# A change to a kernel

A Trainium2 kernel in raw Bass. Each change is traced through the code before it is run; then its result is given, and at the end why.

## The inputs

From the reference program:

~~~python
kernel_name = 'mk_gnn_resnorm_d2_gnn_r32_3a46ba'
~~~

The reference program's inputs, by name, type and shape:

~~~text
x: float32 [50000, 160]
src: int32 [25000]
dst: int32 [25000]
edge_attr_16: float32 [25000, 16]
edge_attr_4: float32 [25000, 4]
edge_attr_64: float32 [25000, 64]
node_vec1: float32 [50000, 1]
L0_gnn_lin1_ws: float32 [64, 64]
L0_gnn_lin1_wv: float32 [32, 32]
L0_gnn_fc_w1: float32 [64, 64]
L0_gnn_fc_w2: float32 [64, 224]
L0_gnn_sc_ws: float32 [64, 96]
L0_gnn_sc_wv: float32 [32, 32]
L0_gnn_lin2_ws: float32 [96, 96]
L0_gnn_lin2_wv: float32 [128, 32]
L1_gnn_Wfc1: float32 [16, 64]
L1_gnn_Wfc2: float32 [64, 192]
L1_gnn_Wsc0: float32 [64, 64]
L1_gnn_Wsc1: float32 [32, 32]
L1_gnn_Wl1_0: float32 [64, 64]
L1_gnn_Wl1_1: float32 [32, 32]
L1_gnn_Wl2_s: float32 [96, 64]
L1_gnn_Wl2_v: float32 [96, 32]
L1_gnn_Wa: float32 [96, 1]
~~~

## The kernel

This version passes the check below. Parts that the changes do not touch are left out, as marked.

~~~python
import math
import numpy as np
import concourse.bass as bass
from concourse import mybir
from contextlib import ExitStack
F32 = mybir.dt.float32
I32 = mybir.dt.int32
ALU = mybir.AluOpType
ACT = mybir.ActivationFunctionType
P = 128
N, E = 50000, 25000
S, V = 64, 32
D = S + 3 * V
M = S + 2 * V
PAIR = 2 * P
NP = -(-E // PAIR)
T = 4
GROUP = T * P
NG = -(-N // GROUP)
N_PAD = NG * GROUP
ROWS = N_PAD + PAIR
H = 64
EPS = 1e-5
WARM = [6, 6]
LAYERS = [
# ... lines 26 to 28 left out
def wait_count(eng, sem, n):
    if not isinstance(n, int) or n > 0:
        eng.wait_ge(sem, n)
def run_stages(eng, base, count, depth, stages):
    assert (count - depth) % 4 == 0
    for k in range(base, base + depth):
        for lag, f in stages:
            if k - lag >= base:
                f(k - lag, k - lag - base, (k - lag) % 4)
    with eng.Fori(base + depth, base + count - 3, 4) as i:
        for r in range(4):
            for lag, f in stages:
                f(i + (r - lag), i + (r - lag - base), (base + depth + r - lag) % 4)
    for k in range(base + count, base + count + depth):
        for lag, f in stages:
            if k - lag < base + count:
                f(k - lag, k - lag - base, (k - lag) % 4)
def landed(j, turn, ring, per=16):
    return (j - turn) * (per // ring) + per
def stored(n, turn):
    return 16 * len(range(turn, n, 4))
def program(nc, A, out):
    ctx = ExitStack()
    with ctx:
        def sb(name, shape, dt=F32):
            return ctx.enter_context(nc.sbuf_tensor(name, shape, dt))
        def two(name, shape, dt=F32):
            return [sb(f"{name}{u}", shape, dt) for u in range(2)] * 2
        def four(name, shape, dt=F32):
            return [sb(f"{name}{u}", shape, dt) for u in range(4)]
        def sem(name):
            return ctx.enter_context(nc.semaphore(name))
        def sem2(name):
            return [sem(f"{name}{u}") for u in range(2)] * 2
        def sem4(name):
            return [sem(f"{name}{u}") for u in range(4)]
        def dram(name, shape):
            return nc.dram_tensor(name, shape, F32, kind="Internal").ap()
        x1_rows = dram("x1_rows", (N_PAD, D))
        table = [dram(f"table{l}", (ROWS, LAYERS[l]["ROW"])) for l in range(2)]
        ident = sb("ident", [P, P])
# ... lines 70 to 79 left out
        earlier = sb("earlier", [P, PAIR])
        spare_row = sb("spare_row", [P, NP, 2])
        spare_i = sb("spare_i", [P, NP, 2], I32)
        minus_half = sb("minus_half", [P, T])
        quarter = sb("quarter", [P, T])
        dst_all = sb("dst_all", [P, NP * 2], I32)
        attr_all = sb("attr_all", [P, NP * 2, 6])
        ea_all = sb("ea_all", [P, NP * 2, 6])
# ... lines 88 to 111 left out
        is_later = two("is_later", [P, 2])
        step = two("step", [P, 2])
        junk = sb("junk", [P, 3 * P])
        xT = four("xT", [M, GROUP])
        zT = four("zT", [T * V, P])
        x1g = four("x1g", [P, T, D])
        x1z = two("x1z", [P, T, V])
        tab = four("tab", [P, T, 192])
        gate = two("gate", [P, T, 96])
        res = four("res", [P, T, D])
        stats = two("stats", [P, T, 6])
        mean2, apart, squares, apart2, var_in, var_e, neg_mean = [
            sb(n, [P, T]) for n in ("mean2", "apart", "squares", "apart2", "var_in", "var_e", "neg_mean")]
        rstd = four("rstd", [P, T])
        shift = four("shift", [P, T])
        y = four("y", [P, T, D])
        small = two("small", [P, T, 4])
        W1 = LAYERS[1]["ROW"]
        tab1 = [t_[:, :, :].rearrange("p t c -> p (t c)")[:, 0:T * W1].rearrange("p (t c) -> p t c", c=W1) for t_ in tab]
        ps = ctx.enter_context(nc.psum_tensor("ps", [P, 8 * 512], F32))
        def bank(b, n=512):
            return ps[:, b * 512:b * 512 + n]
        xgT_ps = bank(0, 384).rearrange("p (k e) -> p k e", k=3)
# ... lines 135 to 137 left out
        midT_ps = bank(4, 768).rearrange("p (k e) -> p k e", k=6)
        o_ps = [bank(6, 2 * (L["SO"] + 128)).rearrange("p (t c) -> p t c", t=2) for L in LAYERS]
        sum_ps = [bank(7, 2 * L["ROW"]).rearrange("p (t c) -> p t c", t=2) for L in LAYERS]
        n0_ps = [ps[:, u * 1024:(u + 1) * 1024].rearrange("p (b c) -> p b c", b=2)[:, :, 0:384]
                 .rearrange("p b (t c) -> p b t c", t=2) for u in range(2)]
        x0_ps = [bank(4 + 2 * u).rearrange("p (t c) -> p t c", t=T) for u in range(2)]
        z0_ps = [bank(5 + 2 * u, T * V).rearrange("p (t c) -> p t c", t=T) for u in range(2)]
        x1T_ps = [bank(2 * u) for u in range(2)]
        z1T_ps = [bank(2 * u + 1, P) for u in range(2)]
        n1_ps = [ps[:, (2 + u) * 1024:(3 + u) * 1024].rearrange("p (b c) -> p b c", b=2)[:, :, 0:2 * D]
                 .rearrange("p b (t c) -> p b t c", t=2) for u in range(2)]
        n0_ps, x0_ps, z0_ps, x1T_ps, z1T_ps, n1_ps = [b * 2 for b in (n0_ps, x0_ps, z0_ps, x1T_ps, z1T_ps, n1_ps)]
        s_w = sem("weights_loaded")
        s_all = sem("edge_arrays_loaded")
        s_fill = sem("weights_cleared")
# ... lines 153 to 193 left out
        s_nxT = sem4("turned_x_loaded")
        s_nx = sem4("node_inputs_loaded")
        s_z1 = sem("self_connection_added")
        s_nT = sem("nodes_turned")
        s_nTsb = sem("nodes_turned_copied")
        s_np = sem("self_connection_done")
        s_xb = sem("x_turned_back")
        s_added = sem("table_row_added")
        s_scgate = sem("gates_scaled")
        s_gate = sem("gates_ready")
        s_f = sem("gated_ready")
        s_res = sem("residual_ready")
        s_bn = sem("stats_ready")
        s_p1, s_p2, s_p3, s_p4 = [sem(f"variance_step{n}") for n in range(4)]
        s_rstd = sem("rstd_ready")
        s_shift = sem("shift_ready")
        s_y = sem("y_ready")
        s_store = sem4("y_stored")
        s_q1 = sem("count_step1")
        s_q2 = sem("count_step2")
        s_q3 = sem("count_step3")
# ... lines 215 to 217 left out
        for l, (w1, w2, l1s, l1v, scs, scv) in enumerate([
                ("L0_gnn_fc_w1", "L0_gnn_fc_w2", "L0_gnn_lin1_ws", "L0_gnn_lin1_wv", "L0_gnn_sc_ws", "L0_gnn_sc_wv"),
                ("L1_gnn_Wfc1", "L1_gnn_Wfc2", "L1_gnn_Wl1_0", "L1_gnn_Wl1_1", "L1_gnn_Wsc0", "L1_gnn_Wsc1")]):
            R = LAYERS[l]["R"]
# ... lines 222 to 224 left out
            SG = LAYERS[l]["SG"]
# ... lines 226 to 243 left out
        for l, w in ((0, wv), (1, wv1)):
            SO = LAYERS[l]["SO"]
# ... lines 246 to 258 left out
        for l in range(2):
            SG = LAYERS[l]["SG"]
# ... lines 261 to 267 left out
        def _(sp):
            sp.dma_start(dst_all[:, :], A["dst_col"]).then_inc(s_all, 16)
            sp.dma_start(attr_all[:, :, :].rearrange("p a b -> p (a b)"), A["attr6"]).then_inc(s_all, 16)
            sp.dma_start(a_all[:, :, :].rearrange("p g t -> p (g t)"), A["a_node"]).then_inc(s_all, 16)
            sp.wait_ge(s_fill, 1)
            for dst, src in loads:
                sp.dma_start(dst, src).then_inc(s_w, 16)
            for l in range(2):
                base = l * NP
                def load_src(j, m, u):
                    wait_count(sp, s_gather[u], landed(j - 4, u, 4, 32))
                    sp.dma_start(src_i[u][:, :], A["src_col"][bass.ds(m, 1)].rearrange("a p t -> p (a t)")).then_inc(s_src[u], 16)
                def load_attr(j, m, u):
                    wait_count(sp, s_hid, j - 3)
                    R2 = 2 * LAYERS[l]["R"]
                    sp.dma_start(attrT[u][0:R2, :], A[f"attrT{l}"][bass.ds(m, 1)].rearrange("a k e -> k (a e)")).then_inc(s_attr[u], 16)
                def load_dst_row(j, m, u):
                    wait_count(sp, s_same, j - 3)
                    sp.dma_start(dst_row[u][:, :], A["dst_row"][bass.ds(m, 1), :].partition_broadcast(P)).then_inc(s_drow[u], 16)
                def clear_table1(j, m, u):
                    sp.dma_start(table[1][bass.ds(m * GROUP, GROUP), :].rearrange("(p t) c -> p (t c)", t=T),
                                 zeros[:, 0:T * LAYERS[1]["ROW"]]).then_inc(s_zero[1], 16)
                assert NP == NG
                run_stages(sp, base, NP, 10, [(0, load_src), (0, load_attr), (4, load_dst_row)] + [(4, clear_table1)] * (l == 0))
                W = LAYERS[l]["ROW"]
                def load_turned(g, m, u):
                    wait_count(sp, s_xb, g - 3)
                    sp.dma_start(xT[u][:, :], A["xT"][bass.ds(m, 1)].rearrange("a k n -> k (a n)")).then_inc(s_nxT[u], 16)
                    sp.dma_start(zT[u][:, :], A["zT"][bass.ds(m, 1)].rearrange("a k n -> k (a n)")).then_inc(s_nxT[u], 16)
                def load_x1(g, m, u):
                    wait_count(sp, s_z1, g - 3 - NG)
                    sp.sem_inc(s_sptick, 1)
                    sp.dma_start(x1g[u][:, :, :].rearrange("p t c -> p (t c)"),
                                 x1_rows[bass.ds(m * GROUP, GROUP), :].rearrange("(p t) c -> p (t c)", t=T)).then_inc(s_nxT[u], 32)
                def load_table(g, m, u):
                    if isinstance(m, int) and m == 0:
                        for v in range(2):
                            sp.wait_ge(s_scat[v], (l + 1) * NP * 16)
                    wait_count(sp, s_res, g - 3)
                    sp.sem_inc(s_sptick, 1)
                    sp.dma_start(tab[u][:, :, :].rearrange("p t c -> p (t c)")[:, 0:T * W],
                                 table[l][bass.ds(m * GROUP, GROUP), :].rearrange("(p t) c -> p (t c)", t=T)).then_inc(s_nx[u], 16)
                if l == 0:
                    run_stages(sp, 0, NG, 10, [(0, load_turned), (2, load_table)])
                    sp.dma_start(table[1][N_PAD:ROWS, :].rearrange("(p t) c -> p (t c)", p=P),
                                 zeros[:, 0:2 * LAYERS[1]["ROW"]]).then_inc(s_zero[1], 16)
                else:
                    for u in range(4):
                        sp.wait_ge(s_store[u], stored(NG, u))
                    run_stages(sp, NG, NG, 10, [(0, load_x1), (2, load_table)])
            for u in range(4):
                sp.wait_ge(s_store[u], stored(2 * NG, u))
        @block.gpsimd
        def _(pool):
            nc.gpsimd.memset(ident[:, :], 0.0)
            nc.gpsimd.memset(earlier[:, :], 1.0)
            nc.gpsimd.memset(minus_half[:, :], -0.5)
            nc.gpsimd.memset(quarter[:, :], 0.25)
            nc.gpsimd.iota(spare_i[:, :, :], pattern=[[0, NP], [P, 2]], base=N_PAD, channel_multiplier=1).then_inc(s_step, 1)
            pool.wait_ge(s_step, 1)
            nc.gpsimd.affine_select(out=ident[:, :], in_=ident[:, :], compare_op=ALU.not_equal, fill=1.0,
                                    base=0, pattern=[[-1, P]], channel_multiplier=1)
# ... lines 330 to 332 left out
            for l in range(2):
                rows, width = (A["x_rows"], D + 1) if l == 0 else (x1_rows, D)
                def gather(j, m, u):
                    wait_count(pool, s_xgT, j - 3)
                    if l == 0:
                        wait_count(pool, s_ea, j - 3)
                    pool.wait_ge(s_src[u], landed(j, u, 4))
                    pool.sem_inc(s_ptick, 1)
                    for t in range(2):
                        pool.indirect_dma_start(
                            out=xg[u][:, t, 0:width], out_offset=None, in_=rows,
                            in_offset=bass.IndirectOffsetOnAxis(ap=src_i[u][:, t:t + 1], axis=0)).then_inc(s_gather[u], 16)
                def scatter(j, m, u):
                    wait_count(pool, s_sumsb, j + 1)
                    wait_count(pool, s_row, j + 1)
                    wait_count(pool, s_scat[(u + 1) % 2], landed(j - 1, (u + 1) % 2, 2, 32))
                    if isinstance(j, int) and j == l * NP:
                        pool.wait_ge(s_zero[l], 16 * (25 if l == 0 else NG + 1))
                    pool.sem_inc(s_ptick, 1)
                    W = LAYERS[l]["ROW"]
                    for t in range(2):
                        pool.indirect_dma_start(
                            out=table[l], out_offset=bass.IndirectOffsetOnAxis(ap=row_i[u][:, t:t + 1], axis=0),
                            in_=sums[u][:, t, 0:W], in_offset=None, compute_op=ALU.add).then_inc(s_scat[u], 16)
                if l == 1:
                    for u in range(4):
                        pool.wait_ge(s_store[u], stored(NG, u))
                run_stages(pool, l * NP, NP, 10, [(0, gather), (7, scatter)])
                def powers(g, m, u):
                    st = stats[u]
                    tt, ts = nc.gpsimd.tensor_tensor, nc.gpsimd.tensor_scalar
                    pool.wait_ge(s_bn, g + 1)
                    wait_count(pool, s_y, g - 3)
                    tt(mean2[:, :], st[:, :, 1], st[:, :, 4], ALU.add)
                    tt(apart[:, :], st[:, :, 1], st[:, :, 4], ALU.subtract)
                    tt(squares[:, :], st[:, :, 2], st[:, :, 5], ALU.add).then_inc(s_p1, 1)
                    pool.wait_ge(s_p1, g + 1)
                    tt(apart2[:, :], apart[:, :], apart[:, :], ALU.mult)
                    ts(neg_mean[:, :], mean2[:, :], -0.5, None, ALU.mult)
                    ts(var_in[:, :], squares[:, :], 1.0 / D, EPS, ALU.mult, ALU.add).then_inc(s_p2, 1)
                    pool.wait_ge(s_p2, g + 1)
                    tt(apart2[:, :], apart2[:, :], quarter[:, :], ALU.mult).then_inc(s_p3, 1)
                    pool.wait_ge(s_p3, g + 1)
                    tt(var_e[:, :], var_in[:, :], apart2[:, :], ALU.add).then_inc(s_p4, 1)
                    pool.wait_ge(s_p4, g + 1)
                    tt(rstd[u][:, :], var_e[:, :], minus_half[:, :], ALU.pow).then_inc(s_rstd, 1)
                    pool.wait_ge(s_rstd, g + 1)
                    tt(shift[u][:, :], neg_mean[:, :], rstd[u][:, :], ALU.mult).then_inc(s_shift, 1)
                def factor(g, m, u):
                    tt = nc.gpsimd.tensor_tensor
                    tb, q = tab1[u], small[u]
                    pool.wait_ge(s_q2, g + 1 - NG)
                    a_of = a_all[:, bass.ds(m, 1), :].rearrange("p g t -> p (g t)")
                    tt(q[:, :, 1], a_of, q[:, :, 1], ALU.mult).then_inc(s_q3, 1)
                    pool.wait_ge(s_q3, g + 1 - NG)
                    tt(q[:, :, 2], q[:, :, 1], tb[:, :, 0], ALU.mult).then_inc(s_q4, 1)
                    pool.wait_ge(s_q4, g + 1 - NG)
                    tt(q[:, :, 3], q[:, :, 2], q[:, :, 1], ALU.mult).then_inc(s_q5, 1)
                def scale_gates(g, m, u):
                    pool.wait_ge(s_gate, g + 1)
                    a = a_all[:, bass.ds(m, 1), :].rearrange("p g t -> p (g t)").unsqueeze(2).to_broadcast([P, T, 96])
                    nc.gpsimd.tensor_tensor(gate[u][:, :, :], gate[u][:, :, :], a, ALU.mult).then_inc(s_scgate, 1)
                if l == 0:
                    run_stages(pool, 0, NG, 10, [(0, scale_gates), (3, powers)])
                else:
                    run_stages(pool, NG, NG, 6, [(0, factor), (1, powers)])
        @block.tensor
        def _(pe):
            mm, turn = nc.tensor.matmul, nc.tensor.transpose
            pe.wait_ge(s_scaled, 1)
            pe.wait_ge(s_pconst, 1)
            for l in range(2):
                L = LAYERS[l]
                SO, R2 = L["SO"], 2 * L["R"]
                def turn_x(j, m, u):
                    pe.wait_ge(s_gather[u], landed(j, u, 4, 32))
                    pe.wait_ge(s_xz, j + 1)
                    wait_count(pe, s_xgTsb, j)
                    for t in range(2):
                        turn(xgT_ps[:, t, :], xg[u][:, t, 0:M], ident[:, :])
                    turn(xgT_ps[0:2 * V, 2, :], xz[u][:, :, :], ident[:, :]).then_inc(s_xgT, 1)
                def hidden(j, m, u):
                    pe.wait_ge(s_attr[u], landed(j, u, 4))
                    wait_count(pe, s_hidsb, j)
                    mm(hidT_ps, fc1[l][0:R2, :], attrT[u][0:R2, :], start=True, stop=True).then_inc(s_hid, 1)
                def first_map(j, m, u):
                    pe.wait_ge(s_xgTsb, j + 1)
                    wait_count(pe, s_hs, j)
                    pe.wait_ge(s_hidsb, j + 1)
                    for t in range(2):
                        mm(h_ps[:, t, 0:M], xgT[u][:, t, :], lin1_m[l][:, :], start=True, stop=True)
                    mm(h_ps[:, :, M:D], xgT[u][0:2 * V, 2, :], lin1_z[l][:, :], start=True, stop=True).then_inc(s_h, 1)
                def edge_weights(j, m, u):
                    wait_count(pe, s_mid, j)
                    for t in range(2):
                        q = slice(t * H, (t + 1) * H)
                        last = mm(w_ps[l][:, t, :], hidT[u][q, :], fc2[l][q, :], start=True, stop=True)
                    last.then_inc(s_wd, 1)
                def turn_mid(j, m, u):
                    pe.wait_ge(s_mid, j + 1)
                    wait_count(pe, s_midTsb, j)
                    for c in range(2):
                        for t in range(2):
                            last = turn(midT_ps[:, 2 * c + t, :], mid[u][:, t, c * P:(c + 1) * P], ident[:, :])
                    if L["cross"]:
                        for t in range(2):
                            last = turn(midT_ps[0:96, 4 + t, :], mid[u][:, t, 256:352], ident[:, :])
                    last.then_inc(s_midT, 1)
# ... lines 441 to 453 left out
                def sum_pair(j, m, u):
                    pe.wait_ge(s_ms, j + 1)
                    pe.wait_ge(s_mv, j + 1)
                    pe.wait_ge(s_same, j + 1)
                    wait_count(pe, s_sumsb, j)
                    mm(sum_ps[l][:, 0, :], same0[u][:, :], msg[l][u][:, 0, :], start=True, stop=False)
                    mm(sum_ps[l][:, 0, :], same1[u][:, 0:P], msg[l][u][:, 1, :], start=False, stop=True)
                    mm(sum_ps[l][:, 1, :], same1[u][:, P:PAIR], msg[l][u][:, 1, :], start=True, stop=True).then_inc(s_sum, 1)
                if l == 1:
                    pe.wait_ge(s_res, NG)
                run_stages(pe, l * NP, NP, 10, [(1, first_map), (0, hidden), (1, edge_weights), (0, turn_x),
                                                (3, second_map), (2, turn_mid), (5, sum_pair)])
                def self_connection(o, z, u, w_m, w_z):
                    for t in range(T):
                        mm(o[:, t // 2, t % 2, 0:z], xT[u][:, t * P:(t + 1) * P], w_m[:, :], start=True, stop=True)
                    for b in range(2):
                        last = mm(o[:, b, :, z:z + V], zT[u][:, :], w_z[:, b * 2 * V:(b + 1) * 2 * V], start=True, stop=True)
                    last.then_inc(s_np, 1)
                def nodes0(g, m, u):
                    pe.wait_ge(s_nxT[u], landed(g, u, 4, 32))
                    wait_count(pe, s_added, g - 1)
                    self_connection(n0_ps[u], 160, u, self_m[0], self_z[0])
                def turn_back(g, m, u):
                    wait_count(pe, s_res, g - 1)
                    for t in range(T):
                        turn(x0_ps[u][:, t, :], xT[u][:, t * P:(t + 1) * P], ident[:, :])
                    turn(z0_ps[u].rearrange("p t c -> p (t c)"), zT[u][:, :], ident[:, :]).then_inc(s_xb, 1)
                def turn1(g, m, u):
                    pe.wait_ge(s_nxT[u], landed(g, u, 4, 32))
                    pe.wait_ge(s_xz, g + 1 + 2 * NP - NG)
                    wait_count(pe, s_nTsb, g - 1 - NG)
                    for t in range(T):
                        turn(x1T_ps[u][:, t * P:(t + 1) * P], x1g[u][:, t, 0:M], ident[:, :])
                    turn(z1T_ps[u], x1z[u][:, :, :], ident[:, :]).then_inc(s_nT, 1)
                def nodes1(g, m, u):
                    pe.wait_ge(s_nTsb, g + 1 - NG)
                    wait_count(pe, s_z1, g - 1 - NG)
                    self_connection(n1_ps[u], M, u, self_m[1], self_z[1])
                pe.wait_ge(s_sumsb, (l + 1) * NP)
                for _ in range(WARM[l]):
                    mm(ps[:, 0:512], ident[:, :], zeros[:, 0:512], start=True, stop=True)
                if l == 0:
                    run_stages(pe, 0, NG, 6, [(0, nodes0), (1, turn_back)])
                else:
                    run_stages(pe, NG, NG, 6, [(0, turn1), (1, nodes1)])
        @block.scalar
        def _(act):
# ... lines 501 to 507 left out
            for l in range(2):
                L = LAYERS[l]
                SO, W = L["SO"], L["ROW"]
                def copy_h(j, m, u):
                    act.wait_ge(s_h, j + 1)
                    if not (isinstance(j, int) and j == (l + 1) * NP - 1):
                        act.wait_ge(s_hid, j + 2)
                    wait_count(act, s_mid, j - 1)
                    copy(hs[u][:, :, 0:D], h_ps[:, :, :])
                    copy(hs[u][:, :, D:D + 2 * V], h_ps[:, :, S:S + 2 * V]).then_inc(s_hs, 1)
                def hidden_act(j, m, u):
                    act.wait_ge(s_hid, j + 1)
                    wait_count(act, s_wd, j - 1)
                    nc.scalar.activation(hidT[u][:, :], hidT_ps, ACT.Silu).then_inc(s_hidsb, 1)
                def copy_z(j, m, u):
                    act.wait_ge(s_gather[u], landed(j, u, 4, 32))
                    wait_count(act, s_xgT, j - 1)
                    copy(xz[u][:, :, :], xg[u][:, :, M:D]).then_inc(s_xz, 1)
                def copy_xT(j, m, u):
                    act.wait_ge(s_xgT, j + 1)
                    wait_count(act, s_h, j - 1)
                    copy(xgT[u][:, 0:2, :], xgT_ps[:, 0:2, :])
                    copy(xgT[u][0:2 * V, 2, :], xgT_ps[0:2 * V, 2, :]).then_inc(s_xgTsb, 1)
                def copy_message(j, m, u):
                    act.wait_ge(s_o, j + 1)
                    wait_count(act, s_sum, j - 1)
                    copy(msg[l][u][:, :, 0:SO], o_ps[l][:, :, 0:SO]).then_inc(s_ms, 1)
                def copy_midT(j, m, u):
                    act.wait_ge(s_midT, j + 1)
                    wait_count(act, s_o, j - 1)
                    last = copy(midT[u][:, 0:4, :], midT_ps[:, 0:4, :])
                    if L["cross"]:
                        last = copy(midT[u][0:96, 4:6, :], midT_ps[0:96, 4:6, :])
                    last.then_inc(s_midTsb, 1)
                def copy_sums(j, m, u):
                    act.wait_ge(s_sum, j + 1)
                    wait_count(act, s_scat[u], landed(j - 2, u % 2, 2, 32))
                    copy(sums[u][:, :, 0:W], sum_ps[l][:, :, :]).then_inc(s_sumsb, 1)
                run_stages(act, l * NP, NP, 10, [(0, copy_z), (1, copy_h), (0, hidden_act), (0, copy_xT),
                                                 (3, copy_message), (2, copy_midT), (5, copy_sums)])
                def gates(g, m, u):
                    act.wait_ge(s_added, g + 1)
                    wait_count(act, s_f, g - 1)
                    for t in range(T):
                        a = a_all[:, bass.ds(m, 1), t:t + 1].rearrange("p g t -> p (g t)")
                        last = nc.scalar.activation(gate[u][:, t, :], tab[u][:, t, 0:96], ACT.Sigmoid, scale=a)
                    last.then_inc(s_gate, 1)
                def copy_z1(g, m, u):
                    act.wait_ge(s_nxT[u], landed(g, u, 4, 32))
                    wait_count(act, s_nT, g - 1 - NG)
                    copy(x1z[u][:, :, :], x1g[u][:, :, M:D]).then_inc(s_xz, 1)
                def copy_nT(g, m, u):
                    act.wait_ge(s_nT, g + 1 - NG)
                    wait_count(act, s_np, g - 1)
                    copy(xT[u][:, :], x1T_ps[u])
                    copy(zT[u][:, :], z1T_ps[u]).then_inc(s_nTsb, 1)
                def normalise(g, m, u):
                    act.wait_ge(s_shift, g + 1)
                    wait_count(act, s_store[u], landed(g - 4, u, 4))
                    for t in range(T):
                        last = nc.scalar.activation(y[u][:, t, :], res[u][:, t, :], ACT.Identity,
                                                    scale=rstd[u][:, t:t + 1], bias=shift[u][:, t:t + 1])
                    last.then_inc(s_y, 1)
                def store(g, m, u):
                    act.wait_ge(s_y, g + 1)
                    act.sem_inc(s_atick, 1)
                    to = x1_rows if l == 0 else out
                    act.dma_start(to[bass.ds(m * GROUP, GROUP), :].rearrange("(p t) c -> p (t c)", t=T),
                                  y[u][:, :, :].rearrange("p t c -> p (t c)")).then_inc(s_store[u], 16)
                run_stages(act, l * NG, NG, 10, ([(0, gates)] if l == 0 else [(0, copy_z1), (1, copy_nT)]) + [(5, store), (4, normalise)])
        @block.vector
        def _(dve):
# ... lines 580 to 596 left out
            def planes(ap):
                return ap.rearrange("p t (i c) -> p t i c", c=V)
            for l in range(2):
                L = LAYERS[l]
                SO = L["SO"]
                def scale_attr(j, m, u):
                    dve.wait_ge(s_gather[u], landed(j, u, 4, 32))
                    at = bass.ds(m * 2, 2)
                    a = xg[u][:, :, D:D + 1].to_broadcast([P, 2, 6])
                    tt(ea_all[:, at, :], attr_all[:, at, :], a, ALU.mult).then_inc(s_ea, 1)
# ... lines 607 to 613 left out
                    def comp(k):
                        return ea_all[:, bass.ds(m * 2, 2), k:k + 3].unsqueeze(3).to_broadcast([P, 2, 3, V])
                    def e0(t):
                        return ea_all[:, bass.ds(m * 2 + t, 1), 0:1].rearrange("p a b -> p (a b)")
# ... lines 618 to 642 left out
                def message_vectors(j, m, u):
                    dve.wait_ge(s_ms, j + 1)
                    wait_count(dve, s_sum, j - 1)
                    e1 = ea_all[:, bass.ds(m * 2, 2), 1:4].unsqueeze(3).to_broadcast([P, 2, 3, V])
                    p32 = o_ps[l][:, :, SO + 3 * V:SO + 4 * V].unsqueeze(2).to_broadcast([P, 2, 3, V])
                    tt(planes(pe1[u][:, :, :]), p32, e1, ALU.mult).then_inc(s_pe1, 1)
                def message_sum(j, m, u):
                    dve.wait_ge(s_pe1, j + 1)
                    tt(msg[l][u][:, :, SO:SO + 3 * V], pe1[u][:, :, :], o_ps[l][:, :, SO:SO + 3 * V], ALU.add).then_inc(s_mv, 1)
                def compare(j, m, u):
                    dve.wait_ge(s_drow[u], landed(j, u, 4))
                    wait_count(dve, s_sum, j - 1)
                    def dst(t):
                        return dst_f[:, bass.ds(m * 2 + t, 1)]
                    nc.vector.tensor_scalar(same0[u][:, :], dst_row[u][:, 0:P], dst(0), None, ALU.is_equal)
                    nc.vector.tensor_scalar(same1[u][:, :], dst_row[u][:, :], dst(1), None, ALU.is_equal).then_inc(s_same, 1)
                def mark_later(j, m, u):
                    dve.wait_ge(s_same, j + 1)
                    dve.sem_inc(s_dtick, 1)
                    ttr = nc.vector.tensor_tensor_reduce
                    ttr(out=junk[:, 0:P], in0=same0[u][:, :], in1=earlier[:, P:PAIR], scale=1.0, scalar=0.0,
                        op0=ALU.mult, op1=ALU.max, accum_out=is_later[u][:, 0:1])
                    ttr(out=junk[:, P:], in0=same1[u][:, :], in1=earlier[:, :], scale=1.0, scalar=0.0,
                        op0=ALU.mult, op1=ALU.max, accum_out=is_later[u][:, 1:2]).then_inc(s_later, 1)
                def step_rows(j, m, u):
                    dve.wait_ge(s_later, j + 1)
                    tt(step[u][:, :], is_later[u][:, :], to_spare[:, bass.ds(m * 2, 2)], ALU.mult).then_inc(s_stepd, 1)
                def choose_rows(j, m, u):
                    wait_count(dve, s_scat[u], landed(j - 2, u % 2, 2, 32))
                    at = bass.ds(m * 2, 2)
                    if l == 0:
                        dve.wait_ge(s_stepd, j + 1)
                        tt(row_i[u][:, :], step[u][:, :], dst_f[:, at], ALU.add)
                        tt(row_all[:, at], step[u][:, :], dst_f[:, at], ALU.add).then_inc(s_row, 1)
                    else:
                        nc.vector.tensor_copy(row_i[u][:, :], row_all[:, at]).then_inc(s_row, 1)
# ... lines 679 to 682 left out
                else:
                    run_stages(dve, NP, NP, 10, [
                        (4, message_vectors), (4, compare), (4, message_sum), (1, products), (5, choose_rows)])
                def add_table(g, m, u):
                    dve.wait_ge(s_np, g + 1)
                    dve.wait_ge(s_nx[u], landed(g, u, 4))
                    t4 = tab[u][:, :, :].rearrange("p (b t) c -> p b t c", b=2)
                    tt(t4, n0_ps[u], t4, ALU.add).then_inc(s_added, 1)
                def gated0(g, m, u):
                    dve.wait_ge(s_scgate, g + 1)
                    wait_count(dve, s_y, g - 3)
                    tt(res[u][:, :, 0:S], tab[u][:, :, 0:S], gate[u][:, :, 0:S], ALU.mult)
                    tt(planes(res[u][:, :, S:D]), planes(tab[u][:, :, 96:192]),
                       gate[u][:, :, S:96].unsqueeze(2).to_broadcast([P, T, 3, V]), ALU.mult).then_inc(s_f, 1)
                def residual0(g, m, u):
                    dve.wait_ge(s_f, g + 1)
                    dve.wait_ge(s_xb, g + 1)
                    tt(res[u][:, :, 0:M], res[u][:, :, 0:M], x0_ps[u], ALU.add)
                    tt(res[u][:, :, M:D], res[u][:, :, M:D], z0_ps[u], ALU.add).then_inc(s_res, 1)
                def residual1(g, m, u):
                    tb, q = tab1[u], small[u]
                    dve.wait_ge(s_nx[u], landed(g, u, 4))
                    wait_count(dve, s_res, g - 1)
                    nc.vector.tensor_scalar(q[:, :, 0], tb[:, :, 161], 1.0, None, ALU.max).then_inc(s_q1, 1)
                    dve.wait_ge(s_np, g + 1)
                    wait_count(dve, s_y, g - 3)
                    def self_connection(t):
                        a = a_all[:, bass.ds(m, 1), t:t + 1].rearrange("p g t -> p (g t)")
                        return stt(res[u][:, t, :], n1_ps[u][:, t // 2, t % 2, :], a, x1g[u][:, t, :], ALU.mult, ALU.add)
                    self_connection(0)
                    dve.wait_ge(s_q1, g + 1 - NG)
                    nc.vector.reciprocal(q[:, :, 1], q[:, :, 0]).then_inc(s_q2, 1)
                    for t in range(1, T):
                        last = self_connection(t)
                    last.then_inc(s_z1, 1)
                def table_row1(g, m, u):
                    dve.wait_ge(s_z1, g + 1 - NG)
                    dve.wait_ge(s_q5, g + 1 - NG)
                    for t in range(T):
                        last = stt(res[u][:, t, :], tab1[u][:, t, 1:161], small[u][:, t, 3:4], res[u][:, t, :], ALU.mult, ALU.add)
                    last.then_inc(s_res, 1)
                def stats_of(g, m, u):
                    dve.wait_ge(s_res, g + 1)
                    wait_count(dve, s_shift, g - 1)
                    for t in range(T):
                        last = nc.vector.bn_stats(stats[u][:, t, :], res[u][:, t, :])
                    last.then_inc(s_bn, 1)
                if l == 0:
                    run_stages(dve, 0, NG, 6, [(2, gated0), (0, add_table), (2, residual0), (3, stats_of)])
                else:
                    run_stages(dve, NG, NG, 6, [(0, residual1), (1, stats_of), (0, table_row1)])
_WEIGHTS = [
# ... lines 735 to 737 left out
def kernel(**inputs):
# ... lines 739 to 745 left out
    turned = padded.reshape(NG, P, T, D).transpose(0, 3, 2, 1).reshape(NG, D, GROUP)
    a_node = np.zeros(N_PAD, a.dtype)
    a_node[:N] = a[:, 0]
    def edges(v, fill=0):
        p = np.full((NP * PAIR,) + v.shape[1:], fill, v.dtype)
        p[:E] = v
        return p.reshape((NP, 2, P) + v.shape[1:])
    src, dst = edges(g["src"]), edges(g["dst"], N)
    attr = edges(g["edge_attr_4"])[..., [0, 1, 2, 3, 1, 2]]
    arrays = {
        "x_rows": np.concatenate([planar, a], 1),
        "xT": turned[:, :M], "zT": turned[:, M:].reshape(NG, V, T, P).transpose(0, 2, 1, 3).reshape(NG, T * V, P),
        "a_node": a_node.reshape(NG, P, T).transpose(1, 0, 2).reshape(P, NG * T),
        "src_col": src.transpose(0, 2, 1),
        "dst_col": dst.transpose(2, 0, 1).reshape(P, NP * 2),
# ... lines 761 to 768 left out
    aps = {k[3:]: nc.dram_tensor(k, v.shape, mybir.dt.from_np(v.dtype), kind="ExternalInput").ap()
           for k, v in arrays.items()}
    out = nc.dram_tensor("out_rows", (N_PAD, D), F32, kind="ExternalOutput").ap()
# ... lines 772 to 776 left out
~~~

## The check

Each version is built for the chip and then run in the instruction-level simulator with its race detector on. The run must end, and the outputs must be finite and agree with the reference within bounds. A version can fail by a data race, a semaphore race, a deadlock, NaN or inf, wrong values, a read of memory that it has not written, or a refusal by the build. The simulator fills memory that was never written with NaN and refuses most reads of bytes that still belong to an earlier tile.

## Change 1, to the kernel above

~~~diff
--- before.py
+++ after.py
@@ -80,8 +80,7 @@
         earlier = sb("earlier", [P, PAIR])
         spare_row = sb("spare_row", [P, NP, 2])
         spare_i = sb("spare_i", [P, NP, 2], I32)
-        minus_half = sb("minus_half", [P, T])
-        quarter = sb("quarter", [P, T])
+        minus_half = sb("minus_half", [P, 2 * T])
         dst_all = sb("dst_all", [P, NP * 2], I32)
         attr_all = sb("attr_all", [P, NP * 2, 6])
         ea_all = sb("ea_all", [P, NP * 2, 6])
@@ -112,18 +111,22 @@
         is_later = two("is_later", [P, 2])
         step = two("step", [P, 2])
         junk = sb("junk", [P, 3 * P])
-        xT = four("xT", [M, GROUP])
-        zT = four("zT", [T * V, P])
+        xzT = four("xzT", [P, GROUP + P])
+        xT = [w[0:M, 0:GROUP] for w in xzT]
+        zT = [w[0:T * V, GROUP:GROUP + P] for w in xzT]
         x1g = four("x1g", [P, T, D])
         x1z = two("x1z", [P, T, V])
         tab = four("tab", [P, T, 192])
         gate = two("gate", [P, T, 96])
         res = four("res", [P, T, D])
-        stats = two("stats", [P, T, 6])
-        mean2, apart, squares, apart2, var_in, var_e, neg_mean = [
-            sb(n, [P, T]) for n in ("mean2", "apart", "squares", "apart2", "var_in", "var_e", "neg_mean")]
-        rstd = four("rstd", [P, T])
-        shift = four("shift", [P, T])
+        stats2 = [sb(f"stats{h}", [P, 2, T, 6]) for h in range(2)]
+        stats = [stats2[u // 2][:, u % 2, :, :] for u in range(4)]
+        mean2, apart, squares, apart2, var_in, var4, neg_mean2, half_rstd = [
+            sb(n, [P, 2 * T]) for n in ("mean2", "apart", "squares", "apart2", "var_in", "var4", "neg_mean2", "half_rstd")]
+        rstd2 = [sb(f"rstd{h}", [P, 2 * T]) for h in range(2)]
+        shift2 = [sb(f"shift{h}", [P, 2 * T]) for h in range(2)]
+        rstd = [rstd2[u // 2][:, u % 2 * T:(u % 2 + 1) * T] for u in range(4)]
+        shift = [shift2[u // 2][:, u % 2 * T:(u % 2 + 1) * T] for u in range(4)]
         y = four("y", [P, T, D])
         small = two("small", [P, T, 4])
         W1 = LAYERS[1]["ROW"]
@@ -138,15 +141,13 @@
         midT_ps = bank(4, 768).rearrange("p (k e) -> p k e", k=6)
         o_ps = [bank(6, 2 * (L["SO"] + 128)).rearrange("p (t c) -> p t c", t=2) for L in LAYERS]
         sum_ps = [bank(7, 2 * L["ROW"]).rearrange("p (t c) -> p t c", t=2) for L in LAYERS]
-        n0_ps = [ps[:, u * 1024:(u + 1) * 1024].rearrange("p (b c) -> p b c", b=2)[:, :, 0:384]
-                 .rearrange("p b (t c) -> p b t c", t=2) for u in range(2)]
-        x0_ps = [bank(4 + 2 * u).rearrange("p (t c) -> p t c", t=T) for u in range(2)]
-        z0_ps = [bank(5 + 2 * u, T * V).rearrange("p (t c) -> p t c", t=T) for u in range(2)]
-        x1T_ps = [bank(2 * u) for u in range(2)]
-        z1T_ps = [bank(2 * u + 1, P) for u in range(2)]
-        n1_ps = [ps[:, (2 + u) * 1024:(3 + u) * 1024].rearrange("p (b c) -> p b c", b=2)[:, :, 0:2 * D]
-                 .rearrange("p b (t c) -> p b t c", t=2) for u in range(2)]
-        n0_ps, x0_ps, z0_ps, x1T_ps, z1T_ps, n1_ps = [b * 2 for b in (n0_ps, x0_ps, z0_ps, x1T_ps, z1T_ps, n1_ps)]
+        def rows_of(b, n):
+            return ps[:, b * 512:(b + 2) * 512].rearrange("p (t c) -> p t c", t=T)[:, :, 0:n]
+        n0_ps = [rows_of(2 * u, 192) for u in range(2)] * 2
+        x0_ps = [rows_of(4 + 2 * u, D) for u in range(2)] * 2
+        x1T_ps = [bank(2 * u) for u in range(2)] * 2
+        z1T_ps = [bank(2 * u + 1, P) for u in range(2)] * 2
+        n1_ps = [rows_of(4 + 2 * u, D) for u in range(2)] * 2
         s_w = sem("weights_loaded")
         s_all = sem("edge_arrays_loaded")
         s_fill = sem("weights_cleared")
@@ -198,16 +199,17 @@
         s_nTsb = sem("nodes_turned_copied")
         s_np = sem("self_connection_done")
         s_xb = sem("x_turned_back")
-        s_added = sem("table_row_added")
         s_scgate = sem("gates_scaled")
         s_gate = sem("gates_ready")
         s_f = sem("gated_ready")
         s_res = sem("residual_ready")
         s_bn = sem("stats_ready")
-        s_p1, s_p2, s_p3, s_p4 = [sem(f"variance_step{n}") for n in range(4)]
+        s_p1, s_p2, s_p3 = [sem(f"variance_step{n}") for n in range(3)]
         s_rstd = sem("rstd_ready")
         s_shift = sem("shift_ready")
         s_y = sem("y_ready")
+        s_y3 = sem("last_tile_of_y_ready")
+        s_ntick = sem("pool_waited_for_nodes")
         s_store = sem4("y_stored")
         s_q1 = sem("count_step1")
         s_q2 = sem("count_step2")
@@ -292,8 +294,7 @@
                 W = LAYERS[l]["ROW"]
                 def load_turned(g, m, u):
                     wait_count(sp, s_xb, g - 3)
-                    sp.dma_start(xT[u][:, :], A["xT"][bass.ds(m, 1)].rearrange("a k n -> k (a n)")).then_inc(s_nxT[u], 16)
-                    sp.dma_start(zT[u][:, :], A["zT"][bass.ds(m, 1)].rearrange("a k n -> k (a n)")).then_inc(s_nxT[u], 16)
+                    sp.dma_start(xzT[u][:, :], A["xzT"][bass.ds(m, 1)].rearrange("a k n -> k (a n)")).then_inc(s_nxT[u], 32)
                 def load_x1(g, m, u):
                     wait_count(sp, s_z1, g - 3 - NG)
                     sp.sem_inc(s_sptick, 1)
@@ -303,7 +304,7 @@
                     if isinstance(m, int) and m == 0:
                         for v in range(2):
                             sp.wait_ge(s_scat[v], (l + 1) * NP * 16)
-                    wait_count(sp, s_res, g - 3)
+                    wait_count(sp, s_res if l else s_np, g - 3)
                     sp.sem_inc(s_sptick, 1)
                     sp.dma_start(tab[u][:, :, :].rearrange("p t c -> p (t c)")[:, 0:T * W],
                                  table[l][bass.ds(m * GROUP, GROUP), :].rearrange("(p t) c -> p (t c)", t=T)).then_inc(s_nx[u], 16)
@@ -322,7 +323,6 @@
             nc.gpsimd.memset(ident[:, :], 0.0)
             nc.gpsimd.memset(earlier[:, :], 1.0)
             nc.gpsimd.memset(minus_half[:, :], -0.5)
-            nc.gpsimd.memset(quarter[:, :], 0.25)
             nc.gpsimd.iota(spare_i[:, :, :], pattern=[[0, NP], [P, 2]], base=N_PAD, channel_multiplier=1).then_inc(s_step, 1)
             pool.wait_ge(s_step, 1)
             nc.gpsimd.affine_select(out=ident[:, :], in_=ident[:, :], compare_op=ALU.not_equal, fill=1.0,
@@ -359,25 +359,33 @@
                         pool.wait_ge(s_store[u], stored(NG, u))
                 run_stages(pool, l * NP, NP, 10, [(0, gather), (7, scatter)])
                 def powers(g, m, u):
-                    st = stats[u]
+                    if u % 2 == 0:
+                        return
+                    h = u // 2
+                    st = stats2[h][:, :, :, :].rearrange("p g t s -> p (g t) s")
                     tt, ts = nc.gpsimd.tensor_tensor, nc.gpsimd.tensor_scalar
                     pool.wait_ge(s_bn, g + 1)
                     wait_count(pool, s_y, g - 3)
-                    tt(mean2[:, :], st[:, :, 1], st[:, :, 4], ALU.add)
                     tt(apart[:, :], st[:, :, 1], st[:, :, 4], ALU.subtract)
-                    tt(squares[:, :], st[:, :, 2], st[:, :, 5], ALU.add).then_inc(s_p1, 1)
+                    tt(squares[:, :], st[:, :, 2], st[:, :, 5], ALU.add)
+                    tt(mean2[:, :], st[:, :, 1], st[:, :, 4], ALU.add).then_inc(s_p1, 2)
                     pool.wait_ge(s_p1, g + 1)
                     tt(apart2[:, :], apart[:, :], apart[:, :], ALU.mult)
-                    ts(neg_mean[:, :], mean2[:, :], -0.5, None, ALU.mult)
-                    ts(var_in[:, :], squares[:, :], 1.0 / D, EPS, ALU.mult, ALU.add).then_inc(s_p2, 1)
+                    ts(var_in[:, :], squares[:, :], 4.0 / D, 4.0 * EPS, ALU.mult, ALU.add).then_inc(s_p2, 2)
+                    ts(neg_mean2[:, :], mean2[:, :], -1.0, None, ALU.mult)
                     pool.wait_ge(s_p2, g + 1)
-                    tt(apart2[:, :], apart2[:, :], quarter[:, :], ALU.mult).then_inc(s_p3, 1)
+                    tt(var4[:, :], var_in[:, :], apart2[:, :], ALU.add).then_inc(s_p3, 2)
                     pool.wait_ge(s_p3, g + 1)
-                    tt(var_e[:, :], var_in[:, :], apart2[:, :], ALU.add).then_inc(s_p4, 1)
-                    pool.wait_ge(s_p4, g + 1)
-                    tt(rstd[u][:, :], var_e[:, :], minus_half[:, :], ALU.pow).then_inc(s_rstd, 1)
+                    tt(half_rstd[:, :], var4[:, :], minus_half[:, :], ALU.pow).then_inc(s_rstd, 2)
                     pool.wait_ge(s_rstd, g + 1)
-                    tt(shift[u][:, :], neg_mean[:, :], rstd[u][:, :], ALU.mult).then_inc(s_shift, 1)
+                    tt(shift2[h][:, :], neg_mean2[:, :], half_rstd[:, :], ALU.mult)
+                    ts(rstd2[h][:, :], half_rstd[:, :], 2.0, None, ALU.mult).then_inc(s_shift, 2)
+                def normalise_last(g, m, u):
+                    pool.wait_ge(s_shift, g + 1)
+                    wait_count(pool, s_store[u], landed(g - 4, u, 4))
+                    pool.sem_inc(s_ntick, 1)
+                    nc.gpsimd.tensor_scalar(y[u][:, T - 1, :], res[u][:, T - 1, :], rstd[u][:, T - 1:T], shift[u][:, T - 1:T],
+                                            ALU.mult, ALU.add).then_inc(s_y3, 1)
                 def factor(g, m, u):
                     tt = nc.gpsimd.tensor_tensor
                     tb, q = tab1[u], small[u]
@@ -393,9 +401,9 @@
                     a = a_all[:, bass.ds(m, 1), :].rearrange("p g t -> p (g t)").unsqueeze(2).to_broadcast([P, T, 96])
                     nc.gpsimd.tensor_tensor(gate[u][:, :, :], gate[u][:, :, :], a, ALU.mult).then_inc(s_scgate, 1)
                 if l == 0:
-                    run_stages(pool, 0, NG, 10, [(0, scale_gates), (3, powers)])
+                    run_stages(pool, 0, NG, 10, [(0, scale_gates), (4, normalise_last), (3, powers)])
                 else:
-                    run_stages(pool, NG, NG, 6, [(0, factor), (1, powers)])
+                    run_stages(pool, NG, NG, 6, [(0, factor), (2, normalise_last), (1, powers)])
         @block.tensor
         def _(pe):
             mm, turn = nc.tensor.matmul, nc.tensor.transpose
@@ -463,21 +471,28 @@
                     pe.wait_ge(s_res, NG)
                 run_stages(pe, l * NP, NP, 10, [(1, first_map), (0, hidden), (1, edge_weights), (0, turn_x),
                                                 (3, second_map), (2, turn_mid), (5, sum_pair)])
-                def self_connection(o, z, u, w_m, w_z):
-                    for t in range(T):
-                        mm(o[:, t // 2, t % 2, 0:z], xT[u][:, t * P:(t + 1) * P], w_m[:, :], start=True, stop=True)
-                    for b in range(2):
-                        last = mm(o[:, b, :, z:z + V], zT[u][:, :], w_z[:, b * 2 * V:(b + 1) * 2 * V], start=True, stop=True)
-                    last.then_inc(s_np, 1)
                 def nodes0(g, m, u):
                     pe.wait_ge(s_nxT[u], landed(g, u, 4, 32))
-                    wait_count(pe, s_added, g - 1)
-                    self_connection(n0_ps[u], 160, u, self_m[0], self_z[0])
+                    wait_count(pe, s_f, g - 1)
+                    o = n0_ps[u]
+                    for t in range(T):
+                        mm(o[:, t, 0:160], xT[u][:, t * P:(t + 1) * P], self_m[0][:, :], start=t % 2 == 0, stop=False,
+                           skip_group_check=True)
+                    for b in range(2):
+                        mm(o[:, 2 * b:2 * b + 2, 160:192], zT[u][:, :], self_z[0][:, b * 2 * V:(b + 1) * 2 * V],
+                           start=False, stop=False, skip_group_check=True)
+                    pe.wait_ge(s_nx[u], landed(g, u, 4))
+                    for t in range(T):
+                        last = mm(o[:, t, :], ident[:, :], tab[u][:, t, :], start=False, stop=True, skip_group_check=True)
+                    last.then_inc(s_np, 1)
                 def turn_back(g, m, u):
                     wait_count(pe, s_res, g - 1)
                     for t in range(T):
-                        turn(x0_ps[u][:, t, :], xT[u][:, t * P:(t + 1) * P], ident[:, :])
-                    turn(z0_ps[u].rearrange("p t c -> p (t c)"), zT[u][:, :], ident[:, :]).then_inc(s_xb, 1)
+                        turn(x0_ps[u][:, t, 0:M], xT[u][:, t * P:(t + 1) * P], ident[:, :])
+                    for b in range(2):
+                        q = slice(b * 2 * V, (b + 1) * 2 * V)
+                        last = turn(x0_ps[u][:, 2 * b:2 * b + 2, M:D], zT[u][q, :], ident[q, q])
+                    last.then_inc(s_xb, 1)
                 def turn1(g, m, u):
                     pe.wait_ge(s_nxT[u], landed(g, u, 4, 32))
                     pe.wait_ge(s_xz, g + 1 + 2 * NP - NG)
@@ -488,12 +503,18 @@
                 def nodes1(g, m, u):
                     pe.wait_ge(s_nTsb, g + 1 - NG)
                     wait_count(pe, s_z1, g - 1 - NG)
-                    self_connection(n1_ps[u], M, u, self_m[1], self_z[1])
+                    o = n1_ps[u]
+                    for t in range(T):
+                        mm(o[:, t, 0:M], xT[u][:, t * P:(t + 1) * P], self_m[1][:, :], start=True, stop=True)
+                    for b in range(2):
+                        last = mm(o[:, 2 * b:2 * b + 2, M:D], zT[u][:, :], self_z[1][:, b * 2 * V:(b + 1) * 2 * V],
+                                  start=True, stop=True)
+                    last.then_inc(s_np, 1)
                 pe.wait_ge(s_sumsb, (l + 1) * NP)
                 for _ in range(WARM[l]):
                     mm(ps[:, 0:512], ident[:, :], zeros[:, 0:512], start=True, stop=True)
                 if l == 0:
-                    run_stages(pe, 0, NG, 6, [(0, nodes0), (1, turn_back)])
+                    run_stages(pe, 0, NG, 6, [(1, turn_back), (0, nodes0)])
                 else:
                     run_stages(pe, NG, NG, 6, [(0, turn1), (1, nodes1)])
         @block.scalar
@@ -546,11 +567,11 @@
                 run_stages(act, l * NP, NP, 10, [(0, copy_z), (1, copy_h), (0, hidden_act), (0, copy_xT),
                                                  (3, copy_message), (2, copy_midT), (5, copy_sums)])
                 def gates(g, m, u):
-                    act.wait_ge(s_added, g + 1)
+                    act.wait_ge(s_np, g + 1)
                     wait_count(act, s_f, g - 1)
                     for t in range(T):
                         a = a_all[:, bass.ds(m, 1), t:t + 1].rearrange("p g t -> p (g t)")
-                        last = nc.scalar.activation(gate[u][:, t, :], tab[u][:, t, 0:96], ACT.Sigmoid, scale=a)
+                        last = nc.scalar.activation(gate[u][:, t, :], n0_ps[u][:, t, 0:96], ACT.Sigmoid, scale=a)
                     last.then_inc(s_gate, 1)
                 def copy_z1(g, m, u):
                     act.wait_ge(s_nxT[u], landed(g, u, 4, 32))
@@ -564,12 +585,13 @@
                 def normalise(g, m, u):
                     act.wait_ge(s_shift, g + 1)
                     wait_count(act, s_store[u], landed(g - 4, u, 4))
-                    for t in range(T):
+                    for t in range(T - 1):
                         last = nc.scalar.activation(y[u][:, t, :], res[u][:, t, :], ACT.Identity,
                                                     scale=rstd[u][:, t:t + 1], bias=shift[u][:, t:t + 1])
                     last.then_inc(s_y, 1)
                 def store(g, m, u):
                     act.wait_ge(s_y, g + 1)
+                    act.wait_ge(s_y3, g + 1)
                     act.sem_inc(s_atick, 1)
                     to = x1_rows if l == 0 else out
                     act.dma_start(to[bass.ds(m * GROUP, GROUP), :].rearrange("(p t) c -> p (t c)", t=T),
@@ -683,22 +705,17 @@
                 else:
                     run_stages(dve, NP, NP, 10, [
                         (4, message_vectors), (4, compare), (4, message_sum), (1, products), (5, choose_rows)])
-                def add_table(g, m, u):
-                    dve.wait_ge(s_np, g + 1)
-                    dve.wait_ge(s_nx[u], landed(g, u, 4))
-                    t4 = tab[u][:, :, :].rearrange("p (b t) c -> p b t c", b=2)
-                    tt(t4, n0_ps[u], t4, ALU.add).then_inc(s_added, 1)
                 def gated0(g, m, u):
                     dve.wait_ge(s_scgate, g + 1)
                     wait_count(dve, s_y, g - 3)
-                    tt(res[u][:, :, 0:S], tab[u][:, :, 0:S], gate[u][:, :, 0:S], ALU.mult)
-                    tt(planes(res[u][:, :, S:D]), planes(tab[u][:, :, 96:192]),
+                    wait_count(dve, s_y3, g - 3)
+                    tt(res[u][:, :, 0:S], n0_ps[u][:, :, 0:S], gate[u][:, :, 0:S], ALU.mult)
+                    tt(planes(res[u][:, :, S:D]), planes(n0_ps[u][:, :, 96:192]),
                        gate[u][:, :, S:96].unsqueeze(2).to_broadcast([P, T, 3, V]), ALU.mult).then_inc(s_f, 1)
                 def residual0(g, m, u):
                     dve.wait_ge(s_f, g + 1)
                     dve.wait_ge(s_xb, g + 1)
-                    tt(res[u][:, :, 0:M], res[u][:, :, 0:M], x0_ps[u], ALU.add)
-                    tt(res[u][:, :, M:D], res[u][:, :, M:D], z0_ps[u], ALU.add).then_inc(s_res, 1)
+                    tt(res[u][:, :, :], res[u][:, :, :], x0_ps[u], ALU.add).then_inc(s_res, 1)
                 def residual1(g, m, u):
                     tb, q = tab1[u], small[u]
                     dve.wait_ge(s_nx[u], landed(g, u, 4))
@@ -706,9 +723,10 @@
                     nc.vector.tensor_scalar(q[:, :, 0], tb[:, :, 161], 1.0, None, ALU.max).then_inc(s_q1, 1)
                     dve.wait_ge(s_np, g + 1)
                     wait_count(dve, s_y, g - 3)
+                    wait_count(dve, s_y3, g - 3)
                     def self_connection(t):
                         a = a_all[:, bass.ds(m, 1), t:t + 1].rearrange("p g t -> p (g t)")
-                        return stt(res[u][:, t, :], n1_ps[u][:, t // 2, t % 2, :], a, x1g[u][:, t, :], ALU.mult, ALU.add)
+                        return stt(res[u][:, t, :], n1_ps[u][:, t, :], a, x1g[u][:, t, :], ALU.mult, ALU.add)
                     self_connection(0)
                     dve.wait_ge(s_q1, g + 1 - NG)
                     nc.vector.reciprocal(q[:, :, 1], q[:, :, 0]).then_inc(s_q2, 1)
@@ -723,12 +741,12 @@
                     last.then_inc(s_res, 1)
                 def stats_of(g, m, u):
                     dve.wait_ge(s_res, g + 1)
-                    wait_count(dve, s_shift, g - 1)
+                    wait_count(dve, s_shift, g - 2 - u % 2)
                     for t in range(T):
                         last = nc.vector.bn_stats(stats[u][:, t, :], res[u][:, t, :])
                     last.then_inc(s_bn, 1)
                 if l == 0:
-                    run_stages(dve, 0, NG, 6, [(2, gated0), (0, add_table), (2, residual0), (3, stats_of)])
+                    run_stages(dve, 0, NG, 6, [(1, gated0), (2, stats_of), (1, residual0)])
                 else:
                     run_stages(dve, NG, NG, 6, [(0, residual1), (1, stats_of), (0, table_row1)])
 _WEIGHTS = [
@@ -754,7 +772,7 @@
     attr = edges(g["edge_attr_4"])[..., [0, 1, 2, 3, 1, 2]]
     arrays = {
         "x_rows": np.concatenate([planar, a], 1),
-        "xT": turned[:, :M], "zT": turned[:, M:].reshape(NG, V, T, P).transpose(0, 2, 1, 3).reshape(NG, T * V, P),
+        "xzT": np.concatenate([turned[:, :M], turned[:, M:].reshape(NG, V, T, P).transpose(0, 2, 1, 3).reshape(NG, T * V, P)], 2),
         "a_node": a_node.reshape(NG, P, T).transpose(1, 0, 2).reshape(P, NG * T),
         "src_col": src.transpose(0, 2, 1),
         "dst_col": dst.transpose(2, 0, 1).reshape(P, NP * 2),
~~~

### Trace

1. The hunks, in order.
 - SBUF: `quarter` goes and `minus_half` becomes [P, 8]. `xT`/`zT` become views of `xzT` [P, 640]. `stats2`, `rstd2` and `shift2` hold pairs of groups, and their single-group views are indexed by u in 0..3.
 - PSUM: `rows_of` gives 256-column rows, two per bank. `n0_ps` sits in banks 0-3, `x0_ps` in 4-7 and `n1_ps` in 4-7; `z0_ps` is gone.
 - Semaphores: `s_added` and the fourth variance step go, `s_y3` and `s_ntick` come.
 - SP: one load of `xzT` adds 32 to `s_nxT`. In layer 0 `load_table` waits on `s_np`.
 - Pool: `powers` returns for even u and counts by 2. `normalise_last` is new. The stage lists become (0, scale_gates), (4, normalise_last), (3, powers) and (0, factor), (2, normalise_last), (1, powers).
 - PE: `nodes0` also accumulates `tab` through `ident`. `turn_back` writes M:D in two halves. The stage order is swapped.
 - ACT: `gates` reads `n0_ps`, `normalise` does T - 1 tiles, and `store` also waits on `s_y3`.
 - DVE: `add_table` is removed, `gated0` reads PSUM, `residual0` is one add, and the `stats_of` wait and the lags change.
 - Host: array `xzT`.

2. SBUF and host shapes. M = 64 + 64 = 128 and T*V = 128, so `xzT` is 512 + 128 = 640 columns on 128 partitions. Four of them take 10,240 bytes per partition, as the separate buffers did. The host concatenates [NG, 128, 512] and [NG, 128, 128] on axis 2, which matches. The single load gives 32 per turn, and `landed(g, u, 4, 32)` expects 8*(g-u)+32: 32 at g=0 and 64 at g=4. This agrees.

3. Accumulation in `nodes0`. Rows t=0,1 share one bank and t=2,3 the next. `start=t % 2 == 0` clears each bank's bits once, at its first matmul. Columns 0:160 of row 1 have clear bits and are overwritten. Columns 160:192 are overwritten by the z matmul, then `tab` is added on all 192. The Trainium skill's PSUM page says a matmul without the first flag overwrites where the bit is clear and adds where it is set, so the sums come out right.

4. `turn_back`. For b=1, zT partitions 64:128 are multiplied by `ident[64:128, 64:128]`, itself an identity of 64. The output is 2 x 32 columns in the row pair 2:4, within one bank. The column offset is 2*256 + 128 from the tile base, so nothing crosses a bank. The operands start at partition 64, and both are fp32 in SBUF.

5. Removed waits of `add_table`: `s_np` and `s_nx`. `nodes0` now waits `s_nx[u]` before reading `tab`, and `gates` waits `s_np`. The DVE reads `n0_ps` after `s_scgate`, which follows `s_gate`, which follows `s_np`. Is `n0_ps[u]` overwritten early? `nodes0(g)` waits `s_f` >= g-1, thus `gated0(g-2)` is finished; at g=2 that is 1. `tab[u]` is refilled at g=4 after `s_np` >= 1. Both orders hold.

6. Stats buffers. `stats_of(4)`, u=0, waits `s_shift` >= 2, and `stats_of(5)` waits 5-2-1 = 2. Both need `powers(1)`, which reads groups 0 and 1. At g=98, u=2, the wait is 96, reached after `powers(95)`. The pairing by h = u//2 also works in layer 1: 98 and 99 have u = 2 and 3.

7. Inside `powers`. `neg_mean2` is issued after the `s_p2` increment. Is it ready when `shift2` is computed? `var4` and `half_rstd` come later on Pool with waits on `s_p3` and `s_rstd`. Each core starts an instruction only after finishing its share of the previous one, and all cores must complete `var4` before `s_p3` counts, so `neg_mean2` is written by then.

8. Pool stage order, layer 0. NG = ceil(50000/512) = 98. `run_stages` walks `for lag, f in stages` inside each k, so list order is program order.
 - k=0, 1, 2: `scale_gates(0..2)` only.
 - k=3: `scale_gates(3)`, then `powers(0, 0, 0)`. There `if u % 2 == 0: return` emits nothing.
 - k=4: `scale_gates(4)`, then `normalise_last(0, 0, 0)`, then `powers(1, 1, 1)`.
 `normalise_last(0)` opens with `pool.wait_ge(s_shift, g + 1)`, which is `s_shift` >= 1. Who has incremented it? The only printed increment is `ts(rstd2...).then_inc(s_shift, 2)` at the end of a `powers` with odd u. The first of those is `powers(1)`, still behind this wait in the same Pool program. `s_shift` is 0.

9. Could another engine supply it? ACT, DVE and Pool's `normalise_last` only wait on `s_shift`. The left-out lines are untouched by the diff, and in the passing version each `powers` supplied exactly the count its waiters used; any earlier extra count would have loosened those waits. Pool is in order, so nothing later passes the wait.

10. Do the others get far enough for Pool to reach that wait? `scale_gates(4)` needs `s_gate` >= 5. `gates(4)` waits `s_np` >= 5 and `s_f` >= 3. In ACT's list `(0, gates)` at k=4 comes before `normalise(0)`, so ACT issues `gates(4)` first. `gated0(2)` waits `s_scgate` >= 3 and no `s_y` yet, because g-3 < 0; `stats_of(1)` precedes it and waits for nothing from `s_shift`. So Pool passes `scale_gates(4)` and stops at `normalise_last(0)`. ACT stops in `normalise(0)` on `s_shift` >= 1, the DVE later on `s_y` or `s_scgate`, and SP on the missing stores.

11. Middle and last trips would show the same pattern: for even g, `normalise_last(g)` needs `powers(g+1)`, which has lag 3 against 4 and therefore falls in the same k, later in the list. In layer 1 at k=100, `normalise_last(98)` needs 99 while `s_shift` is 98, and `powers(99)` follows it. The fault is independent of timing.

12. Weighing. The rearranged PSUM rows, the pair statistics and the buffer reuse traced above close. The remaining build risk is the 64-row transpose with its split output, legal by start partition and bank. The Pool wait on `s_shift` for group 0 is a cycle inside one engine's own program order, certain on every schedule and met at the fifth node step. The run is expected to stop there.

Verdict before the run: it deadlocks (chance of passing: 3 in 100).

### Result

The version deadlocked.

~~~text
DeadlockException: Deadlock detected!
simulate(): machine quiescent with 32 timeline(s) still parked — deadlock:
  Core 0: PL waits for an instruction of its own.
  The program has branches, so an instruction said to be still to come may never run.
  Core 0: PL is stuck at I-1093 (EventSemaphore, just before kernel.py:387): shift_ready (Sem180) is 0 and must be >= 1. PL I-110
~~~

## Trying a fix

Steps 8 and 11 found it: PL, stuck with `shift_ready` (Sem180) at 0 against 1, is `normalise_last(0)` ahead of `powers(1)`; "PL I-110" is cut off. The repair must list `powers` before `normalise_last` in both layers, keeping every lag and wait.

~~~diff
--- before.py
+++ after.py
@@ -402,7 +402,7 @@
                     nc.gpsimd.tensor_tensor(gate[u][:, :, :], gate[u][:, :, :], a, ALU.mult).then_inc(s_scgate, 1)
                 if l == 0:
-                    run_stages(pool, 0, NG, 10, [(0, scale_gates), (4, normalise_last), (3, powers)])
+                    run_stages(pool, 0, NG, 10, [(0, scale_gates), (3, powers), (4, normalise_last)])
                 else:
-                    run_stages(pool, NG, NG, 6, [(0, factor), (2, normalise_last), (1, powers)])
+                    run_stages(pool, NG, NG, 6, [(0, factor), (1, powers), (2, normalise_last)])
         @block.tensor
         def _(pe):
~~~

At k=4 `powers(1)` raises `s_shift` to 2 before `normalise_last(0)` asks for 1; in layer 1 `powers(99)` precedes `normalise_last(98)`. `powers(1)` needs `s_bn` >= 2, which follows from `gated0(1)`, `residual0(1)` and `stats_of(1)` without `s_y3`. No count changes. The remaining risk is a race that the early stop hid, in the PSUM rows or the shared `rstd2` halves; the printed waits appear to order both. Chance of passing: 85 in 100.

The patched version passed the check.

The run passed, so the swapped order ends and meets the bounds; layer 1's line was not tested alone, and the patched version was not run on a chip. The patch cures the fault and gives up no overlap: where `powers` emits work, `normalise_last` needs it. "must list `powers` before `normalise_last`" is too strong: by the code, lags 5 and 3 for `normalise_last` would also put it after the increment.

## Why change 1 failed

The rule comes from the code: on an in-order engine, an increment that a wait needs may not stand behind that wait. Before the change, the printed waits on `s_shift` were on ACT and DVE, and each `powers` served its own group. A chip would hang too (not run): the Trainium skill's page on debugging hangs lists unsatisfiable semaphore waits as a cause, and its TensorE page calls GPSIMD strict FIFO per Q7.

The trace in hindsight. Step 8 decided it, and step 11's layer 1 numbers recount correctly.

Step 10 has false side claims. "`stats_of(1)` precedes it": in `[(1, gated0), (2, stats_of), (1, residual0)]` both fall at k=3, and `gated0(2)` comes first. "SP on the missing stores": `s_xb` ends at 6, because `nodes0(6)` needs `s_f` >= 5 and it stays 4; SP stops in `load_turned(10)`, which needs 7.

Step 9 partly rested on left-out lines; the reported 0 settles it. The first run, which got as far as `simulate()`, already settles step 12's doubt about the build accepting the 64-row transpose, since each version is built before it is run. The patched version's pass bears out the rows and pair buffers, whose results the early stop had left unchecked.

To carry over. When a change delays an increment, check that each same-engine wait that needs it still comes after it in program order. Here `powers` serves two groups at once by returning on even ones, so one step of lag no longer suffices unless the producer also comes first in the list within the same k.
